# A change to a kernel

A Trainium2 kernel in Tile for eight cores. Each change is traced through the code before it is run; then its result is given, and at the end why.

## The inputs

From the reference program:

~~~python
kernel_name = 'mk_adj_preln_d1_adj_1024_ce7db2'
_drawn_inputs = setup_float32
def setup_float32(seed: int = 0):
    np.random.seed(seed)
    _w = jnp.asarray
    def _rec_inputs():
        import jax
        import jax.numpy as jnp
        _gk = jax.random.key(0)
        x = -0.0003929 + 0.9999 * jax.random.normal(jax.random.fold_in(_gk, 1), (32, 512, 1024), jnp.float32)
        _w = (1.0 + jnp.arange(512, dtype=jnp.float32)) ** -0.5
        _w = _w / _w.mean()
        _pij = jnp.clip(0.0078125 * _w[:, None] * _w[None, :], 0.0, 1.0)
        _a = jax.random.uniform(jax.random.fold_in(_gk, 2), (512, 512)) < _pij
        _a = jnp.logical_or(_a, jnp.swapaxes(_a, -1, -2))
        _a = jnp.logical_or(_a, jnp.eye(512, dtype=bool))
        _af = _a.astype(jnp.float32)
        _af = _af * jax.random.uniform(jax.random.fold_in(_gk, 3), (512, 512), jnp.float32, 0.05, 0.198159)
        adj = _af
        return x, adj
    x, adj = _rec_inputs()
    def _L0_gnn_setup():
        import jax, jax.numpy as jnp
        import numpy as np
        NEG_SLOPE = 0.01
        key = jax.random.key(0)
        k1, k2, k3, k4, k5 = jax.random.split(key, 5)
        B, C, N, O = (32, 512, 1024, 512)
        x = jax.random.normal(k1, (B, C, N), dtype=jnp.float32)
        wq = jax.random.normal(k2, (C,), dtype=jnp.float32) * (1.0 / np.sqrt(C))
        wk = jax.random.normal(k3, (C,), dtype=jnp.float32) * (1.0 / np.sqrt(C))
        wm = jax.random.normal(k4, (O, C), dtype=jnp.float32) * (1.0 / np.sqrt(C))
        bm = jax.random.normal(k5, (O,), dtype=jnp.float32) * 0.01
        return {'x': x, 'wq': wq, 'wk': wk, 'wm': wm, 'bm': bm}
    _L0_gnn_all = _L0_gnn_setup()
    _L0_gnn_in = {k: v for k, v in _L0_gnn_all.items() if k in ('wq', 'wk', 'bm', )}
    del _L0_gnn_all
    return {
        "x": x,
        "adj": adj,
        "L0_gnn_wq": _L0_gnn_in["wq"],
        "L0_gnn_wk": _L0_gnn_in["wk"],
        "L0_gnn_bm": _L0_gnn_in["bm"],
    }
def setup_float32(seed=0):
    import zlib
    import numpy as np
    out = dict(_drawn_inputs(seed))
    spreads = {}
    factors = {'L0_gnn_wq': 8.0, 'L0_gnn_wk': 8.0, 'L0_gnn_bm': 6.631}
    for name, (base, spread) in spreads.items():
        noise = np.random.default_rng([zlib.crc32(name.encode()), seed]).standard_normal(out[name].shape)
        drawn = base * np.exp(spread * noise) if base else spread * noise
        out[name] = jnp.asarray(drawn.astype(out[name].dtype))
    for name, factor in factors.items():
        out[name] = (out[name] * factor).astype(out[name].dtype)
    return out
def setup_inputs():
    return {k: jnp.asarray(v).astype(jnp.bfloat16) for k, v in setup_float32(0).items()}
~~~

## The kernel

This version passes the check below.

~~~python
from concourse import mybir, bass
from concourse.libnrt import CoreAddress, logical_to_physical_core_id, get_dma_mask_from_physical
from concourse.masks import make_identity
BF, F32 = mybir.dt.bfloat16, mybir.dt.float32
ALU = mybir.AluOpType
ACT = mybir.ActivationFunctionType
AX = mybir.AxisListType
ENG = mybir.EngineType
NB, CT, NT, OT, N = 4, 4, 8, 4, 1024
NSLOT = 3
SLOPE = 0.01
def input_shard_spec():
    return {"x": (("core_a", "core_b", "hbm"), None, None)}
def route(arm, r):
    me = arm.logical % 8
    phys = logical_to_physical_core_id(arm.logical - me + r, arm.node_id_4)
    at = CoreAddress.from_physical(phys)
    mask = get_dma_mask_from_physical(arm.pa.phys, phys)
    return dict(pid=at.pnc, routing_id=at.rid, dma_engine_mask=mask)
def lanes(arm, r):
    return bin(route(arm, r)["dma_engine_mask"]).count("1")
def kernel(tc, ins, outs):
    nc = tc.nc
    x, out = ins["x"], outs[0]
    with (
        tc.sbuf_pool(name="const", bufs=1) as cp,
        tc.sbuf_pool(name="data", bufs=2) as dp,
        tc.sbuf_pool(name="small", bufs=4) as sp,
        tc.psum_pool(name="pz", bufs=2) as pz,
        tc.psum_pool(name="py", bufs=2) as py,
        tc.psum_pool(name="pm", bufs=1) as pm,
    ):
        land = [[cp.tile([128, N], BF, name=f"land{s}_{t}") for t in range(NSLOT)] for s in range(7)]
        flat = [t[:] for s in land for t in s]
        with tc.collective(replica_groups=[list(range(8))], shared_outs=flat, sems=8 * NSLOT) as cc:
            with tc.manual_schedule(engines={ENG.PE, ENG.DVE, ENG.Activation}):
                body(tc, nc, ins, out, x, cp, dp, sp, pz, py, pm, land, flat, cc)
def body(tc, nc, ins, out, x, cp, dp, sp, pz, py, pm, land, flat, cc):
    V, S, P = nc.vector, nc.scalar, nc.tensor
    xs = [cp.tile([128, CT, N], BF, name=f"x{b}") for b in range(NB)]
    adj = cp.tile([128, OT, 512], BF, name="adj")
    rows = cp.tile([12, 128], BF, name="rows")
    def load0(c):
        nc.sync.dma_start(out=xs[0][:, c], in_=x[0, c * 128:(c + 1) * 128, :])
    def load_adj(h):
        nc.sync.dma_start(out=adj[:, 2 * h:2 * h + 2], in_=ins["adj"][h * 256:(h + 1) * 256, :].rearrange("(t p) c -> p t c", p=128))
    load0(0)
    load0(1)
    load_adj(0)
    load0(2)
    load0(3)
    for i, k in enumerate(("L0_gnn_wq", "L0_gnn_wk", "L0_gnn_bm")):
        nc.gpsimd.dma_start(out=rows[i * 4:(i + 1) * 4, :], in_=ins[k][:].rearrange("(t p) -> t p", p=128))
    load_adj(1)
    for b in range(1, NB):
        nc.sync.dma_start(out=xs[b][:], in_=x[b].rearrange("(t p) n -> p t n", p=128))
    identf = cp.tile([128, 128], F32, name="identf")
    make_identity(nc, identf[:])
    ident = cp.tile([128, 128], BF, name="ident")
    ones = cp.tile([128, 128], BF, name="ones")
    mhalf = cp.tile([128, CT], F32, name="mhalf")
    warm = cp.tile([128, 1], F32, name="warm")
    V.memset(mhalf[:], -0.5)
    S.activation(warm[:], mhalf[:, 0:1], ACT.Exp)
    V.memset(ones[:], 1.0)
    V.tensor_copy(out=ident[:], in_=identf[:])
    H, Y, E, ST = {}, {}, {}, {}
    def stats(b, c):
        if b not in ST:
            ST[b] = {k: sp.tile([128, CT] + w, F32, name=k, bufs=2) for k, w in (("mv", [2]), ("ve", []), ("nm", []), ("rs", []), ("nmr", []))}
        st = sp.tile([128, 2, 6], F32, name="bnst")
        for i in range(2):
            V.bn_stats(out=st[:, i], in_=xs[b][:, c, i * 512:(i + 1) * 512])
        V.bn_aggr(out=ST[b]["mv"][:, c], in_=st[:])
    def stats_act(b, c):
        if b not in ST:
            ST[b] = {k: sp.tile([128, CT] + w, F32, name=k, bufs=2) for k, w in (("mv", [2]), ("ve", []), ("nm", []), ("rs", []), ("nmr", []))}
        sums = sp.tile([128, 2], F32, name="sums", bufs=2)
        junk = cp.tile([128, N], BF, name="junk")
        S.activation(junk[:], xs[b][:, c], ACT.Identity, accum_out=sums[:, 0:1])
        S.activation(junk[:], xs[b][:, c], ACT.Square, accum_out=sums[:, 1:2])
        ST[b]["sums", c] = sums
    def stats_fin(b, c):
        mv, sums = ST[b]["mv"], ST[b]["sums", c]
        ex = sp.tile([128, 2], F32, name="ex", bufs=2)
        V.tensor_scalar(ex[:], sums[:], 1.0 / N, None, ALU.mult)
        V.tensor_copy(out=mv[:, c, 0:1], in_=ex[:, 0:1])
        sq = sp.tile([128, 1], F32, name="msq", bufs=2)
        V.tensor_tensor(sq[:], ex[:, 0:1], ex[:, 0:1], ALU.mult)
        V.tensor_tensor(mv[:, c, 1:2], ex[:, 1:2], sq[:], ALU.subtract)
        V.tensor_scalar(mv[:, c, 1:2], mv[:, c, 1:2], 0.0, None, ALU.max)
    def hid_dve(b, c):
        if b not in H:
            H[b] = dp.tile([128, CT, N], BF, name="h")
        V.tensor_scalar(H[b][:, c], xs[b][:, c], ST[b]["rs"][:, c:c + 1], ST[b]["nmr"][:, c:c + 1], ALU.mult, ALU.add)
        V.tensor_scalar(H[b][:, c], H[b][:, c], 0.0, None, ALU.max)
    def rsq(b, c0, c1):
        t, s = ST[b], slice(c0, c1)
        V.tensor_scalar(t["ve"][:, s], t["mv"][:, s, 1], 1e-5, None, ALU.add)
        V.tensor_scalar(t["nm"][:, s], t["mv"][:, s, 0], -1.0, None, ALU.mult)
        nc.gpsimd.tensor_tensor(t["rs"][:, s], t["ve"][:, s], mhalf[:, s], ALU.pow)
        nc.gpsimd.tensor_tensor(t["nmr"][:, s], t["nm"][:, s], t["rs"][:, s], ALU.mult)
    def hid(b, c):
        if b not in H:
            H[b] = dp.tile([128, CT, N], BF, name="h")
        S.activation(H[b][:, c], xs[b][:, c], ACT.Relu, bias=ST[b]["nmr"][:, c:c + 1], scale=ST[b]["rs"][:, c:c + 1])
    def qk(b):
        E[b] = {}
        ps = pm.tile([128, NT, 2], F32, name="misc")
        for n in range(NT):
            for c in range(CT):
                P.matmul(ps[:, n], H[b][:, c, n * 128:(n + 1) * 128], wqk[:, c], start=c == 0, stop=c == CT - 1)
        qk_fin(b, ps)
    def qk_fin(b, ps):
        t = sp.tile([128, NT, 2], F32, name="qksb", bufs=2)
        V.tensor_copy(out=t[:], in_=ps[:])
        m = sp.tile([128, 1], F32, name="qmp", bufs=2)
        V.tensor_reduce(out=m[:], in_=t[:, :, 0], axis=AX.X, op=ALU.max)
        E[b].update(qk=t, m=m)
    def qmax_pe(b):
        ps = pm.tile([128, 128], F32, name="misc")
        P.transpose(ps[:], E[b]["m"][:].to_broadcast([128, 128]), identf[:])
        E[b]["T"] = ps
    def qmax(b):
        e, t = E[b], E[b]["qk"]
        g = sp.tile([128, 1], F32, name="qmg", bufs=2)
        V.tensor_reduce(out=g[:], in_=e["T"][:], axis=AX.X, op=ALU.max)
        tm = sp.tile([128, NT], F32, name="tm", bufs=2)
        V.tensor_scalar(tm[:], t[:, :, 1], g[:], 0.0, ALU.add, ALU.max)
        nq = sp.tile([128, 2], F32, name="nq", bufs=2)
        V.tensor_scalar(nq[:, 0:1], g[:], -1.0, None, ALU.mult)
        V.tensor_scalar(nq[:, 1:2], g[:], -SLOPE, None, ALU.mult)
        d = sp.tile([128, NT], BF, name="dcol", bufs=2)
        S.activation(d[:], tm[:], ACT.Exp, scale=SLOPE - 1.0)
        e.update(nq=nq, d=d)
    def qexp(b):
        e, t = E[b], E[b]["qk"]
        a = sp.tile([128, NT], F32, name="acol", bufs=2)
        S.activation(a[:], t[:, :, 0], ACT.Exp, bias=e["nq"][:, 0:1])
        cc_ = sp.tile([128, NT], F32, name="ccol", bufs=2)
        S.activation(cc_[:], t[:, :, 0], ACT.Exp, bias=e["nq"][:, 1:2], scale=SLOPE)
        e.update(a=a, c=cc_)
    def bcast(b, col, name, fast=False):
        e = E[b]
        e[name] = dp.tile([128, N], BF, name=name)
        ps = pm.tile([128, NT, 128], BF, name="bc")
        for n in range(NT):
            P.transpose(ps[:, n], e[col][:, n:n + 1].to_broadcast([128, 128]), ident[:])
        if fast:
            V.tensor_copy(out=e[name][:], in_=ps[:].rearrange("p t m -> p (t m)"))
        else:
            S.copy(out=e[name][:], in_=ps[:].rearrange("p t m -> p (t m)"))
    def soft(b, n):
        e = E[b]
        e[n] = dp.tile([128, N], BF, name=f"e{n}")
        V.tensor_scalar(e[n][:], e["D"][:], e["c"][:, n:n + 1], e["a"][:, n:n + 1], ALU.mult, ALU.max)
    def psum_e(b, k):
        e = E[b]
        if k < 4:
            e["s", k] = dp.tile([128, N], BF, name=f"s{k}", bufs=1)
            V.tensor_tensor(e["s", k][:], e[2 * k][:], e[2 * k + 1][:], ALU.add)
        else:
            i, j = {4: (0, 1), 5: (2, 3), 6: (0, 2)}[k]
            V.tensor_tensor(e["s", i][:], e["s", i][:], e["s", j][:], ALU.add)
    def den(b, terms):
        ps = pm.tile([128, NT], F32, name="misc")
        for j in range(NT):
            for i, t in enumerate(terms):
                P.matmul(ps[:, j:j + 1], t[:, j * 128:(j + 1) * 128], ones[:, 0:1], start=i == 0, stop=i == len(terms) - 1)
        rf = sp.tile([128, NT], F32, name="rcolf", bufs=2)
        V.reciprocal(rf[:], ps[:])
        r = sp.tile([128, NT], BF, name="rcol", bufs=2)
        V.tensor_copy(out=r[:], in_=rf[:])
        E[b]["r"] = r
    def ypair(b, half, p, part=None):
        if p == 0 and part in (None, 0):
            Y[b, half] = dp.tile([128, NT, 256], BF, name=f"y{half}")
        if part in (None, 0):
            Y["ps"] = py.tile([128, 2, 256], F32, name="ypsum")
        ps = Y["ps"]
        for i in range(2) if part is None else [part]:
            n = 2 * p + i
            for c in range(CT):
                P.matmul(ps[:, i], H[b][:, c, n * 128:(n + 1) * 128], wT[:, c, half * 256:(half + 1) * 256],
                         start=c == 0, stop=c == CT - 1)
        if part in (None, 1):
            S.copy(out=Y[b, half][:, 2 * p:2 * p + 2], in_=ps[:])
    def main(b, o, hooks={}):
        z = pz.tile([128, N], F32, name="z")
        y = Y[b, o // 2]
        for n in range(NT):
            for f in hooks.get(n, ()):
                f()
            for i in range(2):
                s = slice(i * 512, (i + 1) * 512)
                P.matmul(z[:, s], y[:, n, (o % 2) * 128:(o % 2 + 1) * 128], E[b][n][:, s], start=n == 0, stop=n == NT - 1)
        return z
    def fin1(b, o, z):
        t = dp.tile([128, N], BF, name="t", bufs=4)
        V.tensor_tensor(t[:], z[:], E[b]["R"][:], ALU.mult)
        S.activation(t[:], t[:], ACT.Relu, bias=bm[:, o:o + 1])
        return t
    def fin3(b, o, t):
        V.tensor_tensor(t[:], t[:], xs[b][:, o], ALU.add)
    def ship(b, o, t):
        k = b * OT + o
        slot = k % NSLOT
        for arm in tc.SwitchCoreId([ENG.Pool, ENG.SP], n=128):
            me = arm.logical % 8
            if me:
                if k >= NSLOT:
                    cc.wait_inc(cc.sems[7 * NSLOT + slot], lanes_from0(arm, me), acquire_for_writing=[], block_collective=True)
                cc.remote_dma(land[me - 1][slot][:], t[:], remote_sem=cc.sems[(me - 1) * NSLOT + slot], **route(arm, 0))
                continue
            if k == 0:
                cc.wait_entry_barrier(synchronizes=flat)
            nc.sync.dma_start(out=out[b, o * 128:(o + 1) * 128, :], in_=t[:])
            for s in range(1, 8):
                buf = land[s - 1][slot]
                cc.wait_inc(cc.sems[(s - 1) * NSLOT + slot], lanes(arm, s), acquire=[buf[:]])
                nc.sync.dma_start(out=out[s * NB + b, o * 128:(o + 1) * 128, :], in_=buf[:])
            if k + NSLOT < NB * OT:
                for s in range(1, 8):
                    cc.remote_sem_update(cc.sems[7 * NSLOT + slot], release=[land[s - 1][slot][:]], **route(arm, s))
    def lanes_from0(arm, me):
        return lanes(arm, 0)
    wT = cp.tile([128, CT, 512], BF, name="wT")
    wqk = cp.tile([128, CT, 2], BF, name="wqk")
    bm = cp.tile([128, OT], F32, name="bm")
    def wtrans(h):
        ps = py.tile([128, CT, 256], BF, name="ypsum")
        for c in range(CT):
            for t in range(2):
                P.transpose(ps[:, c, t * 128:(t + 1) * 128], adj[:, 2 * h + t, c * 128:(c + 1) * 128], ident[:])
        S.copy(out=wT[:, :, h * 256:(h + 1) * 256], in_=ps[:])
    stats(0, 0)
    rsq(0, 0, 1)
    stats_act(0, 1)
    wtrans(0)
    hid_dve(0, 0)
    stats(0, 2)
    stats_fin(0, 1)
    rsq(0, 1, 3)
    stats(0, 3)
    rsq(0, 3, 4)
    ps = pm.tile([128, 12], BF, name="misc")
    P.transpose(ps[:], rows[:], ident[:12, :12])
    V.tensor_copy(out=wqk[:], in_=ps[:, 0:8].rearrange("p (j c) -> p c j", j=2))
    V.tensor_copy(out=bm[:], in_=ps[:, 8:12])
    hid(0, 1)
    hid(0, 2)
    hid_dve(0, 3)
    E[0] = {}
    psq = pm.tile([128, NT, 2], F32, name="misc")
    za = [pz.tile([128, 4, 256], F32, name="z") for _ in range(2)]
    def ya_c(c):
        for n in range(NT):
            P.matmul(za[n // 4][:, n % 4], H[0][:, c, n * 128:(n + 1) * 128], wT[:, c, 0:256], start=c == 0 and n % 2 == 0, stop=c == CT - 1 and n % 2 == 1)
    def qk_c(c):
        for n in range(NT):
            P.matmul(psq[:, n], H[0][:, c, n * 128:(n + 1) * 128], wqk[:, c], start=c == 0 and n == 0, stop=c == CT - 1 and n == NT - 1)
    ya_c(0)
    ya_c(1)
    qk_c(0)
    qk_c(1)
    ya_c(2)
    qk_c(2)
    qk_c(3)
    qk_fin(0, psq)
    wtrans(1)
    ya_c(3)
    qmax_pe(0)
    qmax(0)
    qexp(0)
    Y[0, 0] = dp.tile([128, NT, 256], BF, name="y0")
    ypair(0, 1, 0)
    for i in range(2):
        S.copy(out=Y[0, 0][:, 4 * i:4 * i + 2], in_=za[i][:, 0:2])
    bcast(0, "d", "D", True)
    for i in range(2):
        S.copy(out=Y[0, 0][:, 4 * i + 2:4 * i + 4], in_=za[i][:, 2:4])
    for n in range(NT):
        soft(0, n)
    ypair(0, 1, 1)
    ypair(0, 1, 2)
    ypair(0, 1, 3)
    stats_act(1, 2)
    stats_act(1, 3)
    for b in range(NB):
        nx, n2 = b + 1 < NB, b + 2 < NB
        if b == 0:
            z = main(b, 0, {6: [lambda: den(0, [E[0][n] for n in range(NT)])]})
            stats(1, 0)
            stats(1, 1)
            stats_fin(1, 2)
            stats_fin(1, 3)
            rsq(1, 0, 4)
            z1 = main(b, 1, {2: [lambda: bcast(0, "r", "R")]})
            t = fin1(b, 0, z)
            for c in range(4):
                hid(1, c)
            fin3(b, 0, t)
            ship(b, 0, t)
            t = fin1(b, 1, z1)
            fin3(b, 1, t)
            ship(b, 1, t)
            z = main(b, 2, {2: [lambda: qk(1)]})
            qmax_pe(1)
            qmax(1)
            qexp(1)
            t = fin1(b, 2, z)
            ypair(1, 0, 0)
            bcast(1, "d", "D")
            ypair(1, 0, 1)
            fin3(b, 2, t)
            ship(b, 2, t)
            stats(2, 0)
            for n in range(4):
                soft(1, n)
            z = main(b, 3)
            for n in range(4, 8):
                soft(1, n)
            psum_e(1, 0)
            stats_act(2, 2)
            t = fin1(b, 3, z)
            psum_e(1, 1)
            psum_e(1, 2)
            fin3(b, 3, t)
            psum_e(1, 3)
            ypair(1, 0, 2)
            ypair(1, 0, 3)
            for k in range(4, 7):
                psum_e(1, k)
            stats_act(2, 3)
            ship(b, 3, t)
            stats(2, 1)
            stats_fin(2, 2)
            stats_fin(2, 3)
            rsq(2, 0, 4)
            continue
        if b == 1:
            ypair(b, 1, 0)
            ypair(b, 1, 1)
        den(b, [E[b]["s", 0]])
        late = b == 1
        hooks = {4: [lambda b=b: bcast(b, "r", "R")]}
        if nx and not late:
            hooks[2] = [lambda b=b: qk(b + 1)]
        z = main(b, 0, hooks)
        if late:
            for c in range(4):
                hid(2, c)
        elif nx:
            qmax_pe(b + 1)
            qmax(b + 1)
            qexp(b + 1)
        t = fin1(b, 0, z)
        if b == 1:
            ypair(b, 1, 2)
            ypair(b, 1, 3)
        else:
            ypair(b, 1, 0)
            ypair(b, 1, 1)
        if n2:
            stats(b + 2, 0)
        fin3(b, 0, t)
        ship(b, 0, t)
        hooks = {}
        if late:
            hooks[2] = [lambda b=b: qk(b + 1)]
        elif nx:
            hooks[3] = [lambda b=b: bcast(b + 1, "d", "D")]
        if n2:
            stats(b + 2, 1)
        z = main(b, 1, hooks)
        if late:
            qmax_pe(b + 1)
            qmax(b + 1)
            qexp(b + 1)
        elif nx:
            soft(b + 1, 0)
            soft(b + 1, 1)
        t = fin1(b, 1, z)
        if not late:
            ypair(b, 1, 2)
        if nx and not late:
            soft(b + 1, 2)
            soft(b + 1, 3)
        fin3(b, 1, t)
        if not late:
            ypair(b, 1, 3)
        ship(b, 1, t)
        if n2:
            stats(b + 2, 2)
            stats(b + 2, 3)
            rsq(b + 2, 0, 4)
        z = main(b, 2, {2: [lambda b=b: bcast(b + 1, "d", "D")]} if late else {})
        if nx:
            for n in range(0 if late else 4, 8):
                soft(b + 1, n)
        t = fin1(b, 2, z)
        if nx:
            ypair(b + 1, 0, 0)
            psum_e(b + 1, 0)
            psum_e(b + 1, 1)
        fin3(b, 2, t)
        if nx:
            ypair(b + 1, 0, 1)
            psum_e(b + 1, 2)
        if n2:
            hid(b + 2, 0)
            hid(b + 2, 1)
        ship(b, 2, t)
        z = main(b, 3)
        if nx:
            for k in range(3, 7):
                psum_e(b + 1, k)
        t = fin1(b, 3, z)
        if n2:
            hid(b + 2, 2)
        if nx:
            ypair(b + 1, 0, 2)
        fin3(b, 3, t)
        if nx:
            ypair(b + 1, 0, 3)
        if n2:
            hid(b + 2, 3)
        ship(b, 3, t)
~~~

## The check

Each version is built for the chip and then run in the instruction-level simulator with its race detector on. The run must end, and the outputs must be finite and agree with the reference within bounds. A version can fail by a data race, a semaphore race, a deadlock, NaN or inf, wrong values, a read of memory that it has not written, or a refusal by the build. The simulator fills memory that was never written with NaN and refuses most reads of bytes that still belong to an earlier tile. Tile gives a tile its slot at its first write; tiles of one tag take their slots in the order in which the code first writes them, while other ready work may be reordered; a deadlock over slots is found when the kernel is built.

## Change 1, to the kernel above

~~~diff
--- before.py
+++ after.py
@@ -44,13 +44,13 @@
         nc.sync.dma_start(out=xs[0][:, c], in_=x[0, c * 128:(c + 1) * 128, :])
     def load_adj(h):
         nc.sync.dma_start(out=adj[:, 2 * h:2 * h + 2], in_=ins["adj"][h * 256:(h + 1) * 256, :].rearrange("(t p) c -> p t c", p=128))
+    for i, k in enumerate(("L0_gnn_wq", "L0_gnn_wk", "L0_gnn_bm")):
+        (S, nc.gpsimd, nc.gpsimd)[i].dma_start(out=rows[i * 4:(i + 1) * 4, :], in_=ins[k][:].rearrange("(t p) -> t p", p=128))
     load0(0)
     load0(1)
     load_adj(0)
     load0(2)
     load0(3)
-    for i, k in enumerate(("L0_gnn_wq", "L0_gnn_wk", "L0_gnn_bm")):
-        nc.gpsimd.dma_start(out=rows[i * 4:(i + 1) * 4, :], in_=ins[k][:].rearrange("(t p) -> t p", p=128))
     load_adj(1)
     for b in range(1, NB):
         nc.sync.dma_start(out=xs[b][:], in_=x[b].rearrange("(t p) n -> p t n", p=128))
@@ -81,25 +81,22 @@
         S.activation(junk[:], xs[b][:, c], ACT.Square, accum_out=sums[:, 1:2])
         ST[b]["sums", c] = sums
     def stats_fin(b, c):
-        mv, sums = ST[b]["mv"], ST[b]["sums", c]
-        ex = sp.tile([128, 2], F32, name="ex", bufs=2)
-        V.tensor_scalar(ex[:], sums[:], 1.0 / N, None, ALU.mult)
-        V.tensor_copy(out=mv[:, c, 0:1], in_=ex[:, 0:1])
+        mv, sums, G = ST[b]["mv"], ST[b]["sums", c], nc.gpsimd
+        G.tensor_scalar(mv[:, c], sums[:], 1.0 / N, None, ALU.mult)
         sq = sp.tile([128, 1], F32, name="msq", bufs=2)
-        V.tensor_tensor(sq[:], ex[:, 0:1], ex[:, 0:1], ALU.mult)
-        V.tensor_tensor(mv[:, c, 1:2], ex[:, 1:2], sq[:], ALU.subtract)
-        V.tensor_scalar(mv[:, c, 1:2], mv[:, c, 1:2], 0.0, None, ALU.max)
+        G.tensor_tensor(sq[:], mv[:, c, 0:1], mv[:, c, 0:1], ALU.mult)
+        G.tensor_tensor(mv[:, c, 1:2], mv[:, c, 1:2], sq[:], ALU.subtract)
+        G.tensor_scalar(mv[:, c, 1:2], mv[:, c, 1:2], 0.0, None, ALU.max)
     def hid_dve(b, c):
         if b not in H:
             H[b] = dp.tile([128, CT, N], BF, name="h")
         V.tensor_scalar(H[b][:, c], xs[b][:, c], ST[b]["rs"][:, c:c + 1], ST[b]["nmr"][:, c:c + 1], ALU.mult, ALU.add)
         V.tensor_scalar(H[b][:, c], H[b][:, c], 0.0, None, ALU.max)
     def rsq(b, c0, c1):
-        t, s = ST[b], slice(c0, c1)
-        V.tensor_scalar(t["ve"][:, s], t["mv"][:, s, 1], 1e-5, None, ALU.add)
-        V.tensor_scalar(t["nm"][:, s], t["mv"][:, s, 0], -1.0, None, ALU.mult)
-        nc.gpsimd.tensor_tensor(t["rs"][:, s], t["ve"][:, s], mhalf[:, s], ALU.pow)
-        nc.gpsimd.tensor_tensor(t["nmr"][:, s], t["nm"][:, s], t["rs"][:, s], ALU.mult)
+        t, s, G = ST[b], slice(c0, c1), nc.gpsimd
+        G.tensor_scalar(t["ve"][:, s], t["mv"][:, s, 1], 1e-5, None, ALU.add)
+        G.tensor_tensor(t["rs"][:, s], t["ve"][:, s], mhalf[:, s], ALU.pow)
+        G.scalar_tensor_tensor(t["nmr"][:, s], t["mv"][:, s, 0], -1.0, t["rs"][:, s], ALU.mult, ALU.mult)
     def hid(b, c):
         if b not in H:
             H[b] = dp.tile([128, CT, N], BF, name="h")
@@ -238,9 +235,10 @@
     stats_act(0, 1)
     wtrans(0)
     hid_dve(0, 0)
+    stats_fin(0, 1)
+    rsq(0, 1, 2)
     stats(0, 2)
-    stats_fin(0, 1)
-    rsq(0, 1, 3)
+    rsq(0, 2, 3)
     stats(0, 3)
     rsq(0, 3, 4)
     ps = pm.tile([128, 12], BF, name="misc")
@@ -260,16 +258,16 @@
         for n in range(NT):
             P.matmul(psq[:, n], H[0][:, c, n * 128:(n + 1) * 128], wqk[:, c], start=c == 0 and n == 0, stop=c == CT - 1 and n == NT - 1)
     ya_c(0)
+    qk_c(0)
     ya_c(1)
-    qk_c(0)
     qk_c(1)
+    qk_c(2)
     ya_c(2)
-    qk_c(2)
     qk_c(3)
     qk_fin(0, psq)
     wtrans(1)
+    qmax_pe(0)
     ya_c(3)
-    qmax_pe(0)
     qmax(0)
     qexp(0)
     Y[0, 0] = dp.tile([128, NT, 256], BF, name="y0")
~~~

### Trace

1. The diff in order.
   - The loop filling `rows` [12,128] BF moves ahead of `load0(0)`. Its first DMA now goes out on `S`, the other two stay on `nc.gpsimd`.
   - `stats_fin` moves from `V` to `G = nc.gpsimd`, writes `mv[:, c]` directly, and drops the tag `ex`. It touches `sums`, `mv` and `msq`.
   - `rsq` moves wholly to Pool. It drops the write of `nm` and forms `nmr` with one `scalar_tensor_tensor`.
   - In the prologue, `rsq(0, 1, 3)` splits into `rsq(0, 1, 2)` and `rsq(0, 2, 3)`, and `stats_fin(0, 1)` moves before `stats(0, 2)`.
   - The PE order changes: `qk_c(0)` comes before `ya_c(1)`, `qk_c(2)` before `ya_c(2)`, and `qmax_pe(0)` before `ya_c(3)`. Banks touched by the moved calls are those of `z` and `misc`.

2. The `rows` loop. Is `S` bound that early? `V, S, P = nc.vector, nc.scalar, nc.tensor` is the first line of `body`, and `rows` is created just above the loop. The destinations are partitions 0:4, 4:8 and 8:12, which are disjoint, and each source is 512 values seen as [4,128]. BF goes to BF, so nothing is cast; the Trainium skill ties a cast to the GpSimd queue and lets ACT issue plain DMAs. SP and ACT are the two HWDGE issuers, so no third one appears. The reader is `P.transpose(ps[:], rows[:], ident[:12, :12])`, still later in the code, and Tile makes it depend on all three writers. On ACT the DMA now stands before the `warm` activation. It waits on nothing, so it holds nothing back.

3. `stats_fin`, operand by operand. `mv` is [128,4,2] F32, so `mv[:, c]` is [128,2], matching `sums` [128,2]. The first instruction leaves sum/1024 in column 0 and sum of squares/1024 in column 1. `sq` takes the square of column 0. Column 1 becomes column 1 minus `sq`, then its maximum with 0.0. These are the same values the `ex` route gave, with column 1 held in `mv` instead. All operands are SBUF F32, so the ban on PSUM for GpSimd is not met.

4. Can a Pool instruction read stale bytes from the previous Pool instruction? The hazard concerns partitions written by a different Q7 core. Every operand here spans the same 128 partitions with the same partition mapping, so core k reads what core k wrote. Tile also records the read-after-write dependencies on `mv`, `sq`, `ve` and `rs`. This closes on the waits that Tile adds for these dependencies.

5. Does DVE race Pool on `mv`? In the prologue, `stats(0, 2)` writes `mv[:, 2]` on DVE while Pool may still write `mv[:, 1]`. The bytes are 16..23 against 8..15 in each partition, so they do not overlap. For b=1, `stats(1, 0)` and `stats(1, 1)` write columns 0 and 1, and Pool writes 2 and 3. `rsq(1, 0, 4)` reads all four and follows all the writers in the code. For b=2, `stats(2, 0)` and `stats(2, 1)` and both `stats_fin` calls precede `rsq(2, 0, 4)`. For b=3 all four columns come from `stats`, before `rsq(b + 2, 0, 4)`.

6. `rsq` arithmetic. `ve` = variance + 1e-5, and `rs` = `ve` to the power -0.5 with `mhalf`, written by `V.memset(mhalf[:], -0.5)` earlier. `nmr` = (mean × -1.0) × `rs`, which equals the old `nm` × `rs`. Shapes for `rsq(0, 1, 2)` are [128,1]; for `rsq(1, 0, 4)` they are [128,4], with `mv[:, s, 0]` at step 2 elements. In0 is `mv`, the scalar is -1.0 and in1 is `rs`, so the argument order is consistent with the two multiplies. Does GpSimd take `scalar_tensor_tensor`? The Trainium skill does not give a list of opcodes for that engine. It states no refusal either, and the start partitions agree at 0, so the quadrant rule is not met. Some build risk stays with this operand form.

7. `nm` is still created in the `ST` dictionaries. Who reads it? The only former reader was the removed Pool multiply; no line now reads or writes it. A slot is given at the first write, so none is taken and no never-written byte is read.

8. Slots with Pool as the releasing engine. `sums` has bufs=2 and its tiles come in the order (0,1), (1,2), (1,3), (2,2), (2,3). The tile (1,3) needs (0,1) released by Pool's first `tensor_scalar`, which stands in the prologue. The tile (2,2), written in `stats_act(2, 2)`, needs `stats_fin(1, 2)`, which stands before `ship(0, 0)`. The tile (2,3) needs `stats_fin(1, 3)`, at the same place. `msq` has five users over two slots, all on Pool, each released within its own call. `mv` for b=2 needs the Pool reads of `mv` for b=0, all in the prologue; `mv` for b=3 needs `rsq(1, 0, 4)`, before `ship(0, 0)`. No release lies later in the code than the write that wants it.

9. Does more work on Pool close a cycle through `ship`? Its `SwitchCoreId([ENG.Pool, ENG.SP], n=128)` blocks can hold Pool. On a sender with k=3, the wait needs core 0's update for slot 0, sent after that sender's k=0 arrived. `t` for k=0 comes from `hid`-independent work of batch 0, and `ship(0, 0)` precedes this wait on every core. `stats_fin(2, 2)`, `stats_fin(2, 3)` and `rsq(2, 0, 4)` follow `ship(0, 3)`, whose own needs are earlier. The former `rsq` already put Pool work at that point, and the new work has no input produced after it. The increments and waits in `ship` are unchanged, so no count shifts.

10. Prologue cycle check. DVE reaches `hid_dve(0, 0)` and waits for Pool's `rsq(0, 0, 1)`, fed by `stats(0, 0)` earlier on DVE. Even if Pool ran `stats_fin(0, 1)` first, that needs only `stats_act(0, 1)` on ACT, which needs `xs[0]` and stands before the `wtrans(0)` copy. `rsq(0, 2, 3)` follows `stats(0, 2)`; `hid(0, 2)` on ACT then gets `rs[:, 2:3]`. Columns 0, 1, 2, 3 are each produced once before their `hid`.

11. PE reorder: accumulation. Could an interleaved `qk_c` clear bits of `za`? Each `za` tile is 4×256×4 = 4096 bytes, two banks; `psq` sits alone in the `misc` bank. `ya_c(0)` starts each bank at even n; odd n finds clear bits and overwrites. `qk_c(0)` starts at n=0 only, and n=1..7 overwrite. Then c=1, 2, 3 accumulate in ascending order in both groups. `stop` stays at c=3. Bank totals are z 4, ypsum 2, misc 1, bc 1: eight, unchanged.

12. Is every operand ready without a cycle? `qk_c(0)` needs `wqk`, copied by DVE from the `rows` transpose before `hid_dve(0, 3)`. `qk_c(3)` needs `H[0][:, 3]`, which DVE produces before `qk_fin`. Then DVE copies `psq` and reduces to `m`. `wtrans(1)` takes the second `ypsum` slot and needs `load_adj(1)`.

13. `qmax_pe(0)` now precedes `ya_c(3)`. Its `misc` tile needs `psq` released, by the copy in `qk_fin`, and `E[0]["m"]`, by the reduce there. Both DVE instructions depend on `qk_c(3)`, earlier on PE, and not on `ya_c(3)`. `E[0]["m"]` is set by `qk_fin` in Python order too. `qmax(0)` reads `e["T"]` after it. The copies out of `za` come after `ya_c(3)` in the code, so they get complete sums.

14. Weighing. No race, slot cycle, unwritten read or changed value was found. The riskiest new access is Pool's write of `mv[:, c]` beside DVE's `bn_aggr`, closed by distinct columns and by `rsq` following both. The most exposed reorder is `qmax_pe(0)`, closed by `qk_fin(0, psq)` before it. The remaining doubt is whether the build takes `G.scalar_tensor_tensor` on GpSimd. The forecast is a pass.

Verdict before the run: it passes the check (chance of passing: 82 in 100).

### Result

The version was refused by the build.

~~~text
ValueError: I-183: Engine Pool is invalid for TensorScalarPtr instruction. Must be DVE. A scalar_tensor_tensor runs only on the Vector engine (DVE), and the compiler refuses the program. Use nc.vector.scalar_tensor_tensor
~~~

## Trying a fix

Step 6 left this as a build risk. The message's Pool instruction is the `G.scalar_tensor_tensor` that writes `nmr` in `rsq`, the only such call in the code. The same product can stay on Pool as `G.tensor_scalar` into the still declared `nm`, then `G.tensor_tensor`.

~~~diff
--- before.py
+++ after.py
@@ -97,5 +97,6 @@
         G.tensor_scalar(t["ve"][:, s], t["mv"][:, s, 1], 1e-5, None, ALU.add)
         G.tensor_tensor(t["rs"][:, s], t["ve"][:, s], mhalf[:, s], ALU.pow)
-        G.scalar_tensor_tensor(t["nmr"][:, s], t["mv"][:, s, 0], -1.0, t["rs"][:, s], ALU.mult, ALU.mult)
+        G.tensor_scalar(t["nm"][:, s], t["mv"][:, s, 0], -1.0, None, ALU.mult)
+        G.tensor_tensor(t["nmr"][:, s], t["nm"][:, s], t["rs"][:, s], ALU.mult)
     def hid(b, c):
         if b not in H:
~~~

No scalar_tensor_tensor is left, and `nmr` gets the product of the passing kernel. `nm` takes the two slots it held before; its writer and reader are both on Pool in `rsq`, over the same partitions, so no slot cycle opens. The remaining risk is another fault that the refusal hid: Pool's `tensor_scalar` forms, the first `rows` DMA on ACT, or the new PE order. Each looks sound, so a pass is likely. Chance of passing: 88 in 100.

The patched version passed the check.

The run confirms that the two-instruction form builds on Pool and that nothing else in the change fails the check; the patched version was not run on a chip. The patch cures the fault for the check. It gives up the fused multiply and the dropping of `nm`, and keeps `rsq` wholly on Pool. The other place is the message's own: `nc.vector.scalar_tensor_tensor`, which would keep the fusion and put that line on DVE.

## Why change 1 failed

The rule that decides the case comes from the build's message: the fused operation is accepted on one engine alone, whatever its shapes, dtypes and values, so any `rsq` call that is built brings the refusal. The starting kernel was protected by its split: the negation was a `tensor_scalar` on `V`, and only plain `tensor_tensor` calls, for the power and the product, stood on `nc.gpsimd`.

On a chip. The build refuses this version, so no program exists and nothing reaches a chip.

The trace in hindsight. Step 6 asked the right question, "Does GpSimd take `scalar_tensor_tensor`?", and found no ground for a yes. It carried the operand form through as "some build risk", and step 14 kept it as "the remaining doubt" and forecast a pass. The printed warning was that the starting kernel put only `tensor_tensor` on Pool among its explicit compute calls, so this was a new operation for that engine, and the place where the change fused the negation, moved from DVE, with the product already on Pool. The quadrant remark in step 6 was beside the point: it concerns Vector instructions.

Step 9 calls the work behind `t` for k=0 "`hid`-independent"; it depends on `H[0]`, two columns of which `hid` writes, through `ya_c` and `qk_c`. The conclusion about order does not rest on that phrase.

To carry over. When a change moves work to another engine or replaces an operation with a fused one, check each operation name against the engines that accept it: `scalar_tensor_tensor` is refused on Pool, while plain `tensor_scalar` and `tensor_tensor` built there in this case.
